# A change to a kernel

A Trainium2 kernel in Tile for eight cores. Each change is traced through the code before it is run; then its result is given, and at the end why.

## The inputs

From the reference program:

~~~python
kernel_name = 'mk_xattn_seq_d2_seqx_r2_06daf4'
~~~

The reference program's inputs, by name, type and shape, before any split over the cores:

~~~text
x: bfloat16 [8, 512, 1024]
ctx_2048: bfloat16 [8, 512, 1024]
L0_xattn_Wq: bfloat16 [64, 512]
L0_xattn_bq: bfloat16 [64]
L0_xattn_Wk: bfloat16 [64, 512]
L0_xattn_bk: bfloat16 [64]
L0_xattn_Wv: bfloat16 [512, 512]
L0_xattn_bv: bfloat16 [512]
L1_xattn_theta_w: bfloat16 [256, 512]
L1_xattn_theta_b: bfloat16 [256]
L1_xattn_phi_w: bfloat16 [256, 512]
L1_xattn_phi_b: bfloat16 [256]
L1_xattn_g_w: bfloat16 [256, 512]
L1_xattn_g_b: bfloat16 [256]
L1_xattn_w_w: bfloat16 [512, 256]
L1_xattn_w_b: bfloat16 [512]
L1_xattn_bn_gamma: bfloat16 [512]
L1_xattn_bn_beta: bfloat16 [512]
L1_xattn_bn_mean: bfloat16 [512]
L1_xattn_bn_var: bfloat16 [512]
~~~

## The kernel

This version passes the check below.

~~~python
from concourse import bass, mybir
from concourse.libnrt import (
    PhysicalAddress,
    get_dma_mask_from_physical,
    logical_to_physical_core_id,
)
from concourse.masks import make_identity
BF = mybir.dt.bfloat16
F32 = mybir.dt.float32
ACT = mybir.ActivationFunctionType
ALU = mybir.AluOpType
AX = mybir.AxisListType
PSUM = bass.MemoryType.PSUM
ET = mybir.EngineType
W = 256
NCH = 1024 // W
NB = 4
NS = 2
def input_shard_spec():
    s = (("core_a", "core_b", "hbm"), None, None)
    return {"x": s, "ctx_2048": s}
class Op:
    def __init__(self, name, engs, deps, emit, slot=None, reads=None, pin=None):
        self.name, self.engs, self.emit, self.slot, self.pin = name, engs, emit, slot, pin
        self.deps = list(deps)
        self.users = []
        self.readers = []
        self.prio = None
        self.reads = reads
        if reads is not None:
            reads.readers.append(self)
            self.deps.append(reads)
        for d in self.deps:
            if isinstance(d, Op):
                d.users.append(self)
class Plan:
    def __init__(self):
        self.ops = []
        self.by = {}
    def add(self, name, engs, deps, emit, **kw):
        op = Op(name, engs, deps, emit, **kw)
        self.ops.append(op)
        self.by[name] = op
        return op
    @staticmethod
    def pe_scale(t):
        return 1.63 if t < 5.0 else 0.82 if t < 8.4 else 1.0
    def schedule(self, order):
        for i, n in enumerate(order):
            self.by[n].prio = float(i)
        assert all(o.prio is not None for o in self.ops if "PE" in o.engs), [
            o.name for o in self.ops if "PE" in o.engs and o.prio is None
        ]
        def prio(o):
            if o.prio is None:
                o.prio = min([prio(u) for u in o.users], default=1e6) - 0.01
            return o.prio
        for o in self.ops:
            prio(o)
        free = {"PE": 0.6, "DVE": 0.5, "ACT": 3.6, "POOL": 8.0}
        slots = {"b": [[0.0, None] for _ in range(NB)], "s": [[0.0, None] for _ in range(NS)]}
        todo = list(self.ops)
        fin, out = {}, []
        def ready(o, e):
            t = 0.0
            for d in o.deps:
                if isinstance(d, Op):
                    if d not in fin:
                        return None
                    f, de = fin[d]
                    lat = 0.0 if (de == "PE" and e == "PE") else 0.2 if de == "PE" else 0.13
                    t = max(t, f + lat)
                else:
                    t = max(t, d)
            if o.slot:
                best = None
                for k, (ft, owner) in enumerate(slots[o.slot]):
                    if owner is not None:
                        if any(r not in fin for r in owner.readers):
                            continue
                        ft = max([fin[r][0] + 0.13 for r in owner.readers], default=fin[owner][0])
                    if best is None or ft < best[0]:
                        best = (ft, k)
                if best is None:
                    return None
                o.cand = best[1]
                t = max(t, best[0])
            return t
        while todo:
            best = None
            for e in free:
                rs = [(r, o) for o in todo if e in o.engs for r in (ready(o, e),) if r is not None]
                if not rs:
                    continue
                t0 = max(free[e], min(r for r, _ in rs))
                eps = 0.02 if e == "PE" else 0.08
                r, o = min(((r, o) for r, o in rs if r <= t0 + eps), key=lambda x: x[1].prio)
                st = max(r, free[e])
                if best is None or st < best[0]:
                    best = (st, e, o)
            assert best, [o.name for o in todo]
            st, e, o = best
            dur = o.engs[e]
            if len(o.engs) > 1:
                for e2, d2 in o.engs.items():
                    s2 = max(free[e2], ready(o, e2))
                    if s2 + d2 < st + dur - 1e-9:
                        st, e, dur = s2, e2, d2
            if o.slot:
                ready(o, e)
                slots[o.slot][o.cand][1] = o
                o.place = o.cand
            if e == "PE":
                dur *= self.pe_scale(st)
            free[e] = st + dur
            fin[o] = (st + dur, e)
            todo.remove(o)
            out.append((st, len(out), o, e))
        out.sort(key=lambda x: x[:2])
        return out
def kernel(tc, ins, outs):
    nc = tc.nc
    with (
        tc.tile_pool(name="wp", bufs=1) as wp,
        tc.tile_pool(name="ps", bufs=1, space=PSUM) as ps,
    ):
        with tc.manual_schedule(engines={ET.PE, ET.Activation, ET.DVE, ET.Pool, ET.SP}):
            och = compute(nc, ins, wp, ps)
        gather(tc, wp, och, outs[0])
def compute(nc, ins, wp, ps):
    pe, act, dve, pool, sp = nc.tensor, nc.scalar, nc.vector, nc.gpsimd, nc.sync
    ENG = {"PE": pe, "ACT": act, "DVE": dve, "POOL": pool}
    def sb(shape, dt, name):
        return wp.tile(shape, dt, name=name)
    x2 = [sb([128, 4, 256], BF, f"x2_{j}") for j in range(4)]
    x1 = [sb([128, 4, 256], BF, f"x1_{j}") for j in range(4)]
    x2r = ins["ctx_2048"][0].rearrange("(t p) n -> p t n", p=128)
    x1r = ins["x"][0].rearrange("(t p) n -> p t n", p=128)
    wv = [sb([128, 4, 256], BF, f"wv{h}") for h in range(2)]
    wvr = ins["L0_xattn_Wv"].rearrange("(t p) c -> p t c", p=128)
    wqk = sb([128, 512], BF, "wqk")
    va = sb([32, 128], BF, "va")
    vb = sb([32, 128], BF, "vb")
    warm = sb([128, 512], BF, "warm")
    dve.memset(warm[:], 0.0)
    dve.memset(va[:], 0.0)
    dve.memset(vb[:], 0.0)
    at = {}
    clock = [1.3]
    def load(q, key, dst, src, dur):
        q.dma_start(out=dst, in_=src)
        clock[0] += dur
        at[key] = clock[0] + 1.0
    def load_x(q, n, dst, src, j):
        load(q, f"{n}_{j}", dst[j][:], src[:, :, j * 256 : (j + 1) * 256], 0.8)
    def load_w(q, n, key, t, c):
        w = sb([128, t, c], BF, "w_" + n)
        load(q, n, w[:], ins[key].rearrange("(t p) c -> p t c", p=128), 0.8)
        return w
    wphi = load_w(sp, "wphi", "L1_xattn_phi_w", 2, 512)
    wg = load_w(act, "wg", "L1_xattn_g_w", 2, 512)
    load_x(sp, "x2", x2, x2r, 0)
    for i, key in enumerate(("L0_xattn_bq", "L0_xattn_bk")):
        load(act, "va", va[i : i + 1, 0:64], ins[key].rearrange("(t p) -> t p", t=1), 0.01)
    load(act, "va", va[2:6, :], ins["L1_xattn_bn_var"].rearrange("(t p) -> t p", p=128), 0.01)
    load_x(sp, "x2", x2, x2r, 1)
    load(sp, "wqk", wqk[0:64, :], ins["L0_xattn_Wq"][:, :], 0.2)
    load(sp, "wqk", wqk[64:128, :], ins["L0_xattn_Wk"][:, :], 0.2)
    load_x(sp, "x2", x2, x2r, 2)
    load_x(sp, "x2", x2, x2r, 3)
    load_x(sp, "x1", x1, x1r, 0)
    wth = load_w(sp, "wth", "L1_xattn_theta_w", 2, 512)
    load(sp, "wv0", wv[0][:], wvr[:, :, 0:256], 0.8)
    load(sp, "wv1", wv[1][:], wvr[:, :, 256:512], 0.8)
    ww = load_w(sp, "ww", "L1_xattn_w_w", 4, 256)
    for j in range(1, 4):
        load_x(sp, "x1", x1, x1r, j)
    at["va"] = 6.6
    ident = sb([128, 128], BF, "ident")
    make_identity(nc, ident[:])
    pgb = sb([128, 512], BF, "pgb")
    pool.dma_start(out=pgb[:, 0:256], in_=ins["L1_xattn_phi_b"][:].partition_broadcast(128))
    pool.dma_start(out=pgb[:, 256:512], in_=ins["L1_xattn_g_b"][:].partition_broadcast(128))
    rows = [
        ("L0_xattn_bv", 4), ("L1_xattn_theta_b", 2), ("L1_xattn_w_b", 4),
        ("L1_xattn_bn_gamma", 4), ("L1_xattn_bn_beta", 4), ("L1_xattn_bn_mean", 4),
    ]
    r0, vo = 0, {}
    for key, n in rows:
        pool.dma_start(out=vb[r0 : r0 + n, :], in_=ins[key].rearrange("(t p) -> t p", p=128))
        vo[key] = r0
        r0 += n
    plan = Plan()
    add = plan.add
    live = {}
    def bank(op, shape, dt):
        t = ps.tile(shape, dt, name=f"{op.slot}{op.place}_{op.name}", tag=f"{op.slot}{op.place}")
        live[op.name] = t
        return t
    def cp(e, d, s):
        if e is act:
            act.copy(d, s)
        else:
            e.tensor_copy(d, s)
    COPY = {"DVE": 0.6, "ACT": 0.48}
    COPYT = {"DVE": 0.34, "ACT": 0.48}
    pre = sb([128, 2], F32, "pre")
    act.activation(pre[:, 0:1], warm[:, 0:1], ACT.Sqrt)
    def group(name, deps, dur, shape, dt, mms, slot="b"):
        def emit(e, op):
            p = bank(op, shape, dt)
            mms(p)
        return add(name, {"PE": dur}, deps, emit, slot=slot)
    def evac(name, g, engs, f, deps=()):
        return add(name, engs, deps, lambda e, op: f(e, live[g.name]), reads=g)
    def warm_up(name, n):
        def mms(p):
            for _ in range(n):
                pe.matmul(p[:], warm[:, 0:128], warm[:], start=True, stop=True)
        group(name, [], 0.263 * n, [128, 512], F32, mms)
    def transposes(name, deps, srcs, dst, extra=()):
        def mms(p):
            for i, s in enumerate(srcs):
                pe.transpose(p[:, i * 128 : (i + 1) * 128], s, ident[:])
        g = group(name, [2.7, *deps], 0.066 * len(srcs), [128, 128 * len(srcs)], BF, mms)
        def ev(e, p):
            src = p[:]
            if len(dst.shape) == 3:
                src = src.rearrange("p (a b) -> p a b", b=dst.shape[2])
            cp(e, dst, src)
        return evac(name + "e", g, COPYT, ev)
    warm_up("wu0", 6)
    def w_T(n, w, dst):
        return [
            transposes(
                f"{n}{t}", [at["w" + n[:-1]]],
                [w[:, o, (t + u) * 128 : (t + u + 1) * 128] for u in range(2) for o in range(2)],
                dst[:, t : t + 2, :],
            )
            for t in (0, 2)
        ]
    pgT = sb([128, 4, 512], BF, "pgT")
    pgTe = w_T("phiT", wphi, pgT[:, :, 0:256]) + w_T("gT", wg, pgT[:, :, 256:512])
    thT = sb([128, 4, 256], BF, "thT")
    thTe = w_T("thT", wth, thT[:])
    wqT = sb([128, 4, 2, 64], BF, "wqT")
    wkT = sb([128, 4, 64], BF, "wkT")
    def wqk_mms(p):
        for t in range(4):
            pe.transpose(p[:, t, :], wqk[:, t * 128 : (t + 1) * 128], ident[:])
    g = group("wqkT", [at["wqk"], 2.7], 0.264, [128, 4, 128], BF, wqk_mms)
    C64 = {"DVE": 0.25, "ACT": 0.27}
    wTe = {"k": evac("kTe", g, C64, lambda e, p: cp(e, wkT[:], p[:, :, 64:128]))}
    wTe["q"] = [
        evac(f"qTe{h}", g, C64, lambda e, p, h=h: cp(e, wqT[:, :, h, :], p[:, :, 0:64])) for h in range(2)
    ]
    vca = sb([128, 6], F32, "vca")
    inv = sb([128, 4], F32, "inv")
    dup = add("dup", {"DVE": 0.1}, [at["va"]], lambda e, op: dve.tensor_copy(va[0:2, 64:128], va[0:2, 0:64]))
    g = group("veca", [dup], 0.05, [128, 32], BF, lambda p: pe.transpose(p[:], va[:], ident[0:32, 0:32]))
    vcae = evac("vcae", g, {"DVE": 0.1}, lambda e, p: dve.tensor_copy(vca[:], p[:, 0:6]))
    i1 = add("inv1", {"DVE": 0.1}, [vcae], lambda e, op: dve.tensor_scalar(inv[:], vca[:, 2:6], 1e-5, None, ALU.add))
    def sqrt_exp(e, op):
        act.activation(inv[:], inv[:], ACT.Sqrt)
        act.activation(pre[:, 1:2], warm[:, 0:1], ACT.Exp)
    i2 = add("sqrt", {"ACT": 1.5}, [i1], sqrt_exp)
    i3 = add("inv3", {"DVE": 0.1}, [i2], lambda e, op: dve.reciprocal(inv[:], inv[:]))
    vcb = sb([128, 22], F32, "vcb")
    sc = sb([128, 4], F32, "sc")
    cst = sb([128, 4], F32, "cst")
    wws = sb([128, 4, 256], BF, "wws")
    def col(key, i=0, n=1):
        return vcb[:, vo[key] + i : vo[key] + i + n]
    g = group("vecb", [13.0], 0.05, [128, 32], BF, lambda p: pe.transpose(p[:], vb[:], ident[0:32, 0:32]))
    vcbe = evac("vcbe", g, {"DVE": 0.1}, lambda e, p: dve.tensor_copy(vcb[:], p[:, 0:22]))
    bvc = sb([128, 4], BF, "bvc")
    bvce = evac("bvce", g, {"DVE": 0.1}, lambda e, p: dve.tensor_copy(bvc[:], p[:, 0:4]))
    thb = sb([128, 2], F32, "thb")
    def thbv(p):
        for o in range(2):
            for t in range(4):
                pe.matmul(
                    p[:, o : o + 1], thT[:, t, o * 128 : (o + 1) * 128], bvc[:, t : t + 1], start=t == 0, stop=t == 3
                )
    g = group("thbv", [bvce, *thTe], 0.4, [128, 2], F32, thbv)
    thbe = evac("thbe", g, {"DVE": 0.1},
                lambda e, p: dve.tensor_add(thb[:], p[:], col("L1_xattn_theta_b", 0, 2)), [vcbe])
    def fold(e, op):
        pool.tensor_mul(sc[:], col("L1_xattn_bn_gamma", 0, 4), inv[:])
        pool.tensor_sub(cst[:], col("L1_xattn_w_b", 0, 4), col("L1_xattn_bn_mean", 0, 4))
        pool.tensor_mul(cst[:], cst[:], sc[:])
        pool.tensor_add(cst[:], cst[:], col("L1_xattn_bn_beta", 0, 4))
        pool.tensor_add(cst[:], cst[:], col("L0_xattn_bv", 0, 4))
        pool.tensor_scalar(sc[:], sc[:], 1.0 / 1024, None, ALU.mult)
        for t in range(4):
            pool.tensor_scalar(wws[:, t, :], ww[:, t, :], sc[:, t : t + 1], 1.0, ALU.mult, ALU.mult)
    fo = add("fold", {"POOL": 2.6}, [vcbe, i3, at["ww"]], fold)
    wT = sb([128, 2, 512], BF, "wT")
    wTe2 = [
        transposes(f"wT{t}", [fo], [wws[:, o, t * 128 : (t + 1) * 128] for o in range(4)], wT[:, t, :])
        for t in range(2)
    ]
    K = sb([128, 512], BF, "K")
    Q = sb([128, 1024], BF, "Q")
    def qk_evac(dst, bi):
        def ev(e, p):
            if e is act:
                act.activation(dst, p[:], ACT.Identity, bias=vca[:, bi : bi + 1])
            else:
                dve.tensor_scalar(dst, p[:], vca[:, bi : bi + 1], None, ALU.add)
        return ev
    QKC = {"DVE": 0.4, "ACT": 0.36}
    Ke, Qe = [], []
    for h in range(2):
        def kmm(p, h=h):
            for t in range(4):
                for u in range(2):
                    pe.matmul(
                        p[u * 64 : u * 64 + 64, :], wkT[:, t, :], x2[h + 2 * u][:, t, :], start=t == 0, stop=t == 3
                    )
        g = group(f"K{h}", [at["x2_3"], wTe["k"]], 0.63, [128, 256], F32, kmm)
        Ke.append(evac(f"K{h}e", g, QKC, qk_evac(K[:, h * 256 : (h + 1) * 256], 1), [vcae]))
    for h in range(4):
        def qmm(p, h=h):
            for t in range(4):
                pe.matmul(
                    p[:], wqT[:, t, :, :].rearrange("p a b -> p (a b)"), x1[h][:, t, :], start=t == 0, stop=t == 3
                )
        g = group(f"Q{h}", [at[f"x1_{h}"], *wTe["q"]], 0.53, [128, 256], F32, qmm)
        Qe.append(evac(f"Q{h}e", g, QKC, qk_evac(Q[:, h * 256 : (h + 1) * 256], 0), [vcae]))
    PG = sb([128, 8, 512], BF, "PG")
    def xt(j, t):
        return x2[j // 2][:, t, (j % 2) * 128 : (j % 2) * 128 + 128]
    PGe = []
    for j in range(8):
        def pgmm(p, j=j):
            for t in range(4):
                pe.matmul(p[:], xt(j, t), pgT[:, t, :], start=t == 0, stop=t == 3)
        g = group(f"PG{j}", [at[f"x2_{j // 2}"], *pgTe], 1.05, [128, 512], F32, pgmm)
        PGe.append(evac(f"PG{j}e", g, {"DVE": 0.61}, lambda e, p, j=j: dve.tensor_add(PG[:, j, :], p[:], pgb[:]), [9.5]))
    PT = sb([128, 8, 1024], BF, "PT")
    PTe = []
    for i in range(8):
        P = sb([128, 1024], BF, f"P{i}")
        nm, sm, rs = (sb([128, 1], F32, f"{n}{i}") for n in ("nm", "sm", "rs"))
        dg = sb([128, 128], BF, f"dg{i}")
        def smm(s, i=i):
            for h in range(2):
                lo = 64 * h
                pe.matmul(
                    s[:, h * 512 : (h + 1) * 512], Q[lo : lo + 64, i * 128 : (i + 1) * 128],
                    K[lo : lo + 64, :], start=True, stop=True,
                )
        g = group(f"S{i}", [*Ke, Qe[i // 2]], 0.37, [128, 1024], F32, smm, slot="s")
        mx = evac(f"mx{i}", g, {"DVE": 1.14},
                  lambda e, s, nm=nm: dve.tensor_reduce(nm[:], s[:], AX.X, ALU.max, negate=True))
        ex = evac(f"ex{i}", g, {"ACT": 1.1},
                  lambda e, s, P=P, nm=nm, sm=sm: act.activation(P[:], s[:], ACT.Exp, bias=nm[:], accum_out=sm[:]),
                  [mx])
        def diag(e, op, rs=rs, sm=sm, dg=dg):
            dve.reciprocal(rs[:], sm[:])
            dve.tensor_scalar(dg[:], ident[:], rs[:], None, ALU.mult)
        d = add(f"D{i}", {"DVE": 0.37}, [ex], diag)
        res = []
        for h in range(2):
            def tmm(p, h=h, P=P, dg=dg):
                for j in range(4):
                    m = h * 4 + j
                    pe.matmul(p[:, j, :], P[:, m * 128 : (m + 1) * 128], dg[:], start=True, stop=True)
            g = group(f"T{i}{h}", [d], 0.264, [128, 4, 128], F32, tmm)
            res.append(evac(f"T{i}{h}e", g, COPY,
                            lambda e, p, h=h, i=i: cp(e, PT[:, h * 4 : h * 4 + 4, i * 128 : (i + 1) * 128], p[:])))
        PTe.append(res)
    MT = sb([128, 2, 256], BF, "MT")
    MTe = []
    for t in range(2):
        def mmm(p, t=t):
            for j in range(8):
                pe.matmul(
                    p[:], PG[:, j, 256 + t * 128 : 256 + (t + 1) * 128], PG[:, j, 0:256], start=j == 0, stop=j == 7
                )
        g = group(f"M{t}", PGe, 1.05, [128, 256], F32, mmm)
        MTe.append(evac(f"M{t}e", g, {"DVE": 0.33, "ACT": 0.27}, lambda e, p, t=t: cp(e, MT[:, t, :], p[:])))
    BT = sb([128, 2, 512], BF, "BT")
    BTe = []
    for t in range(2):
        def bmm(p, t=t):
            for u in range(2):
                pe.matmul(p[:], MT[:, u, t * 128 : (t + 1) * 128], wT[:, u, :], start=u == 0, stop=u == 1)
        g = group(f"B{t}", [*MTe, *wTe2], 0.53, [128, 512], F32, bmm)
        BTe.append(evac(f"B{t}e", g, COPY, lambda e, p, t=t: cp(e, BT[:, t, :], p[:])))
    F = sb([128, 2, 512], BF, "F")
    Fe = []
    for o in range(2):
        def fmm(p, o=o):
            for h in range(2):
                for t in range(4):
                    pe.matmul(
                        p[:, h * 256 : (h + 1) * 256], thT[:, t, o * 128 : (o + 1) * 128], wv[h][:, t, :],
                        start=t == 0, stop=t == 3,
                    )
        g = group(f"F{o}", [*thTe, at["wv1"]], 1.05, [128, 512], F32, fmm)
        Fe.append(evac(f"F{o}e", g, COPY, lambda e, p, o=o: cp(e, F[:, o, :], p[:])))
    ET_ = sb([128, 4, 512], BF, "ET")
    Ee = []
    for t in range(4):
        def emm(p, t=t):
            for u in range(2):
                pe.matmul(p[:], F[:, u, t * 128 : (t + 1) * 128], BT[:, u, :], start=u == 0, stop=False)
            for o in range(4):
                pe.matmul(
                    p[:, o * 128 : (o + 1) * 128], wv[t // 2][:, o, (t % 2) * 128 : (t % 2) * 128 + 128], ident[:],
                    start=False, stop=o == 3,
                )
        g = group(f"E{t}", [*Fe, *BTe], 0.8, [128, 512], F32, emm)
        Ee.append(evac(f"E{t}e", g, COPY, lambda e, p, t=t: cp(e, ET_[:, t, :], p[:])))
    VT = sb([128, 8, 512], BF, "VT")
    VTe = []
    for j in range(8):
        def vmm(p, j=j):
            for t in range(4):
                pe.matmul(p[:], xt(j, t), ET_[:, t, :], start=t == 0, stop=t == 3)
        g = group(f"V{j}", Ee, 1.05, [128, 512], F32, vmm)
        VTe.append(evac(f"V{j}e", g, COPY, lambda e, p, j=j: cp(e, VT[:, j, :], p[:])))
    och = [sb([128, 4, W], BF, f"och{k}") for k in range(NCH)]
    for k in range(NCH):
        th = sb([128, 2, W], BF, f"th_{k}")
        the = []
        for o in range(2):
            def thm(p, o=o, k=k):
                for t in range(4):
                    pe.matmul(p[:], thT[:, t, o * 128 : (o + 1) * 128], x1[k][:, t, :], start=t == 0, stop=t == 3)
            def thev(e, p, o=o, th=th):
                if e is act:
                    act.activation(th[:, o, :], p[:], ACT.Identity, bias=thb[:, o : o + 1])
                else:
                    dve.tensor_scalar(th[:, o, :], p[:], thb[:, o : o + 1], None, ALU.add)
            g = group(f"th{k}{o}", [at[f"x1_{k}"], *thTe], 0.53, [128, W], F32, thm)
            the.append(evac(f"the{k}{o}", g, {"DVE": 0.4, "ACT": 0.36}, thev, [thbe]))
        for c in range(4):
            def om(p, k=k, c=c, th=th):
                for o in range(2):
                    pe.matmul(p[:], BT[:, o, c * 128 : (c + 1) * 128], th[:, o, :], start=o == 0, stop=False)
                for j in range(8):
                    pe.matmul(
                        p[:], VT[:, j, c * 128 : (c + 1) * 128], PT[:, j, k * W : (k + 1) * W],
                        start=False, stop=j == 7,
                    )
            def oe(e, p, k=k, c=c):
                dve.scalar_tensor_tensor(
                    out=och[k][:, c, :], in0=p[:], scalar=cst[:, c : c + 1], in1=x1[k][:, c, :],
                    op0=ALU.add, op1=ALU.add,
                )
            g = group(f"o{k}{c}", [*VTe, *the, *BTe, *PTe[2 * k], *PTe[2 * k + 1]], 1.32, [128, W], F32, om)
            evac(f"oe{k}{c}", g, {"DVE": 0.4}, oe, [fo]).prio = 0.0
    def T(i):
        return [f"T{i}0", f"T{i}1"]
    order = ["wu0", "phiT0", "phiT2", "gT0", "gT2", "PG0", "PG1", "wqkT", "veca", "PG2", "PG3", "PG4", "PG5"]
    order += ["K0", "K1", "Q0", "S0", "PG6", "PG7", "thT0", "thT2", "S1", "vecb", "F0", "F1", "wT0", "wT1"]
    order += ["M0", "M1", "B0", "B1", "thbv", *T(0), *T(1), "E0", "E1", "E2", "E3", "th00", "th01"]
    order += ["Q1"] + [f"V{j}" for j in range(8)]
    for k in range(NCH):
        n = k + 1
        fill = [[], [], [], []]
        if n < NCH:
            fill = [
                [f"S{2 * n}", f"S{2 * n + 1}"],
                [f"th{n}0", f"T{2 * n}0"],
                [f"T{2 * n}1", f"th{n}1", f"T{2 * n + 1}0"],
                [f"T{2 * n + 1}1"] + [f"Q{n + 1}"] * (n + 1 < NCH),
            ]
        for c in range(4):
            order += [f"o{k}{c}", *fill[c]]
    for st, _, op, e in plan.schedule(order):
        op.emit(ENG[e], op)
    return och
def gather(tc, wp, och, out):
    nc = tc.nc
    pieces = [(k, c, 1, ((1, 8),)) for k in range(NCH - 1) for c in range(4)]
    pieces += [(NCH - 1, c, 1, ((1, 4), (4, 8))) for c in range(3)] + [(NCH - 1, 3, 1, ((1, 4), (4, 6), (6, 8)))]
    bufs = []
    for i, (k, c, n, groups) in enumerate(pieces):
        for lo, hi in groups:
            bufs.append((i, lo, hi, wp.tile([128, hi - lo, n * W], BF, name=f"in{i}_{lo}")))
    with tc.collective(
        replica_groups=[list(range(8))], shared_outs=[b[3][:] for b in bufs], sems=len(bufs)
    ) as cc:
        for arm in tc.SwitchCoreId([ET.Pool, ET.SP], n=512):
            rank = arm.logical % 8
            base = arm.logical - rank
            me = int(arm) % 128
            phys = [logical_to_physical_core_id(base + r, arm.node_id_4, trn_type="TRN2") for r in range(8)]
            masks = [get_dma_mask_from_physical(p, phys[0]) for p in phys]
            cnt = [bin(m).count("1") for m in masks]
            def view(b, k, c, n):
                return out[b][c * 128 : (c + n) * 128, k * W : (k + 1) * W].rearrange("(t p) n -> p t n", p=128)
            if rank:
                assert phys[rank] == me
                dst = PhysicalAddress.from_phys(phys[0], node_id=arm.node_id_4)
                for j, (i, lo, hi, buf) in enumerate(bufs):
                    k, c, n, _ = pieces[i]
                    if lo <= rank < hi:
                        cc.remote_dma(
                            buf[:, rank - lo, :], och[k][:, c : c + n, :].rearrange("p t n -> p (t n)"),
                            remote_sem=cc.sems[j], pid=dst.pnc, routing_id=dst.rid, dma_engine_mask=masks[rank],
                        )
            else:
                cc.wait_entry_barrier(synchronizes=[])
                done = -1
                for j, (i, lo, hi, buf) in enumerate(bufs):
                    k, c, n, _ = pieces[i]
                    if i != done:
                        nc.sync.dma_start(out=view(0, k, c, n), in_=och[k][:, c : c + n, :])
                        done = i
                    cc.wait_inc(cc.sems[j], sum(cnt[lo:hi]), acquire=[buf[:]])
                    if n == 1:
                        nc.sync.dma_start(
                            out=out[lo:hi, c * 128 : (c + 1) * 128, k * W : (k + 1) * W].rearrange("r p n -> p r n"),
                            in_=buf[:],
                        )
                    else:
                        for r in range(lo, hi):
                            nc.sync.dma_start(
                                out=view(r, k, c, n), in_=buf[:, r - lo, :].rearrange("p (t n) -> p t n", t=n)
                            )
~~~

## The check

Each version is built for the chip and then run in the instruction-level simulator with its race detector on. The run must end, and the outputs must be finite and agree with the reference within bounds. A version can fail by a data race, a semaphore race, a deadlock, NaN or inf, wrong values, a read of memory that it has not written, or a refusal by the build. The simulator fills memory that was never written with NaN and refuses most reads of bytes that still belong to an earlier tile. Tile gives a tile its slot at its first write; tiles of one tag take their slots in the order in which the code first writes them, while other ready work may be reordered; a deadlock over slots is found when the kernel is built. The race detector takes semaphore waits and drains, with what follows from them, as order. Queue order serves between TensorE's matmuls and transposes, except in the row-tile case below; on another engine it does not order a compute instruction's write after an earlier compute instruction's read, whatever the distance. It also counts as data races, when nothing orders them, two engines on one PSUM bank and 32-partition quadrant, reads included; two matmuls from different row tiles of one tiling mode into one bank and quadrant; and two Pool instructions in which different Q7 cores both read or both write the same 16 partitions, the cores being counted from each operand's start partition. A wait on an engine's compute instruction covers its earlier compute instructions. Most reads of SBUF or PSUM bytes last written under another tensor's name are refused, padding included.

## Change 1, to the kernel above

~~~diff
--- before.py
+++ after.py
@@ -57,7 +57,7 @@
             return o.prio
         for o in self.ops:
             prio(o)
-        free = {"PE": 0.6, "DVE": 0.5, "ACT": 3.6, "POOL": 8.0}
+        free = {"PE": 0.6, "DVE": 0.5, "ACT": 3.6, "POOL": 8.0, "NET": 0.0}
         slots = {"b": [[0.0, None] for _ in range(NB)], "s": [[0.0, None] for _ in range(NS)]}
         todo = list(self.ops)
         fin, out = {}, []
@@ -125,19 +125,20 @@
         tc.tile_pool(name="ps", bufs=1, space=PSUM) as ps,
     ):
         with tc.manual_schedule(engines={ET.PE, ET.Activation, ET.DVE, ET.Pool, ET.SP}):
-            och = compute(nc, ins, wp, ps)
+            och = compute(tc, ins, wp, ps)
         gather(tc, wp, och, outs[0])
-def compute(nc, ins, wp, ps):
+def compute(tc, ins, wp, ps):
+    nc = tc.nc
     pe, act, dve, pool, sp = nc.tensor, nc.scalar, nc.vector, nc.gpsimd, nc.sync
-    ENG = {"PE": pe, "ACT": act, "DVE": dve, "POOL": pool}
+    ENG = {"PE": pe, "ACT": act, "DVE": dve, "POOL": pool, "NET": None}
     def sb(shape, dt, name):
         return wp.tile(shape, dt, name=name)
     x2 = [sb([128, 4, 256], BF, f"x2_{j}") for j in range(4)]
     x1 = [sb([128, 4, 256], BF, f"x1_{j}") for j in range(4)]
     x2r = ins["ctx_2048"][0].rearrange("(t p) n -> p t n", p=128)
     x1r = ins["x"][0].rearrange("(t p) n -> p t n", p=128)
-    wv = [sb([128, 4, 256], BF, f"wv{h}") for h in range(2)]
-    wvr = ins["L0_xattn_Wv"].rearrange("(t p) c -> p t c", p=128)
+    wvo = sb([64, 512], BF, "wvo")
+    wvc = sb([128, 4, 64], BF, "wvc")
     wqk = sb([128, 512], BF, "wqk")
     va = sb([32, 128], BF, "va")
     vb = sb([32, 128], BF, "vb")
@@ -170,14 +171,17 @@
     load_x(sp, "x2", x2, x2r, 3)
     load_x(sp, "x1", x1, x1r, 0)
     wth = load_w(sp, "wth", "L1_xattn_theta_w", 2, 512)
-    load(sp, "wv0", wv[0][:], wvr[:, :, 0:256], 0.8)
-    load(sp, "wv1", wv[1][:], wvr[:, :, 256:512], 0.8)
     ww = load_w(sp, "ww", "L1_xattn_w_w", 4, 256)
     for j in range(1, 4):
         load_x(sp, "x1", x1, x1r, j)
     at["va"] = 6.6
     ident = sb([128, 128], BF, "ident")
     make_identity(nc, ident[:])
+    pid = pool.partition_id()
+    mine_rows = bass.ds(pid * 64, 64)
+    pool.dma_start(out=wvo[:], in_=ins["L0_xattn_Wv"][mine_rows, :])
+    pool.dma_start(out=wvc[:], in_=ins["L0_xattn_Wv"].rearrange("(t p) c -> p t c", p=128)[:, :, mine_rows])
+    at["wvs"] = 10.0
     pgb = sb([128, 512], BF, "pgb")
     pool.dma_start(out=pgb[:, 0:256], in_=ins["L1_xattn_phi_b"][:].partition_broadcast(128))
     pool.dma_start(out=pgb[:, 256:512], in_=ins["L1_xattn_g_b"][:].partition_broadcast(128))
@@ -389,31 +393,40 @@
                 pe.matmul(p[:], MT[:, u, t * 128 : (t + 1) * 128], wT[:, u, :], start=u == 0, stop=u == 1)
         g = group(f"B{t}", [*MTe, *wTe2], 0.53, [128, 512], F32, bmm)
         BTe.append(evac(f"B{t}e", g, COPY, lambda e, p, t=t: cp(e, BT[:, t, :], p[:])))
-    F = sb([128, 2, 512], BF, "F")
-    Fe = []
-    for o in range(2):
-        def fmm(p, o=o):
-            for h in range(2):
-                for t in range(4):
-                    pe.matmul(
-                        p[:, h * 256 : (h + 1) * 256], thT[:, t, o * 128 : (o + 1) * 128], wv[h][:, t, :],
-                        start=t == 0, stop=t == 3,
-                    )
-        g = group(f"F{o}", [*thTe, at["wv1"]], 1.05, [128, 512], F32, fmm)
-        Fe.append(evac(f"F{o}e", g, COPY, lambda e, p, o=o: cp(e, F[:, o, :], p[:])))
+    mine = sb([128, 6, 64], BF, "mine")
+    every = sb([128, 8, 6, 64], BF, "every")
+    def fmm(p):
+        for o in range(2):
+            for t in range(4):
+                pe.matmul(p[:, o, :], thT[:, t, o * 128 : (o + 1) * 128], wvc[:, t, :], start=t == 0, stop=t == 3)
+    g = group("F", [*thTe, at["wvs"]], 0.35, [128, 2, 64], F32, fmm)
+    f1 = evac("Fe", g, {"DVE": 0.25, "ACT": 0.27}, lambda e, p: cp(e, mine[:, 0:2, :], p[:]))
+    def wmm(p):
+        for t in range(4):
+            pe.transpose(p[:, t, :], wvo[:, t * 128 : (t + 1) * 128], ident[0:64, 0:64])
+    g = group("wvT", [at["wvs"]], 0.2, [128, 4, 64], BF, wmm)
+    f2 = evac("wvTe", g, {"DVE": 0.25, "ACT": 0.27}, lambda e, p: cp(e, mine[:, 2:6, :], p[:]))
+    def share(e, op):
+        with tc.collective(replica_groups=[list(range(8))], shared_outs=[every[:]], sems=1) as cc:
+            (recv,) = cc.sems
+            ev, mi = every[:].rearrange("p r a b -> p r (a b)"), mine[:].rearrange("p a b -> p (a b)")
+            cc.remote_dma_broadcast_einops(ev, mi, remote_sem=recv, repeat="R p f -> S p R f")
+            cc.wait_inc(recv, 16, acquire=[every[:]])
+    bc = add("bc", {"POOL": 0.3}, [f1, f2], share)
+    land = add("land", {"NET": 8.5}, [bc], lambda e, op: None)
     ET_ = sb([128, 4, 512], BF, "ET")
     Ee = []
     for t in range(4):
         def emm(p, t=t):
             for u in range(2):
-                pe.matmul(p[:], F[:, u, t * 128 : (t + 1) * 128], BT[:, u, :], start=u == 0, stop=False)
-            for o in range(4):
-                pe.matmul(
-                    p[:, o * 128 : (o + 1) * 128], wv[t // 2][:, o, (t % 2) * 128 : (t % 2) * 128 + 128], ident[:],
-                    start=False, stop=o == 3,
-                )
-        g = group(f"E{t}", [*Fe, *BTe], 0.8, [128, 512], F32, emm)
-        Ee.append(evac(f"E{t}e", g, COPY, lambda e, p, t=t: cp(e, ET_[:, t, :], p[:])))
+                pe.matmul(p[:], every[:, 2 * t : 2 * t + 2, u, :], BT[:, u, :], start=u == 0, stop=u == 1)
+        def ee(e, p, t=t):
+            dve.tensor_add(
+                ET_[:, t, :].rearrange("p (r i) -> p r i", r=8), p[:].rearrange("p (r i) -> p r i", r=8),
+                every[:, :, 2 + t, :],
+            )
+        g = group(f"E{t}", [land, *BTe], 0.53, [128, 512], F32, emm)
+        Ee.append(evac(f"E{t}e", g, {"DVE": 0.61}, ee))
     VT = sb([128, 8, 512], BF, "VT")
     VTe = []
     for j in range(8):
@@ -456,7 +469,7 @@
     def T(i):
         return [f"T{i}0", f"T{i}1"]
     order = ["wu0", "phiT0", "phiT2", "gT0", "gT2", "PG0", "PG1", "wqkT", "veca", "PG2", "PG3", "PG4", "PG5"]
-    order += ["K0", "K1", "Q0", "S0", "PG6", "PG7", "thT0", "thT2", "S1", "vecb", "F0", "F1", "wT0", "wT1"]
+    order += ["K0", "K1", "Q0", "S0", "PG6", "PG7", "thT0", "thT2", "wvT", "F", "S1", "vecb", "wT0", "wT1"]
     order += ["M0", "M1", "B0", "B1", "thbv", *T(0), *T(1), "E0", "E1", "E2", "E3", "th00", "th01"]
     order += ["Q1"] + [f"V{j}" for j in range(8)]
     for k in range(NCH):
~~~

### Trace

1. The diff, hunk by hunk.
 - `free` gains an engine `"NET"`.
 - `compute` takes `tc`, and `ENG["NET"]` is None.
 - The two `wv` tiles become `wvo` [64, 512] and `wvc` [128, 4, 64].
 - The two SP loads of `wv` go. A Pool `partition_id` and two Pool DMAs with a dynamic slice `bass.ds(pid * 64, 64)` arrive, with `at["wvs"] = 10.0`.
 - `F0`/`F1` become one group `F` of 64 columns. Group `wvT` is new. Both are evacuated into `mine` [128, 6, 64].
 - `share` broadcasts `mine` into `every` [128, 8, 6, 64] with one semaphore, and `land` models the delay.
 - `E` has two matmuls and a DVE add in place of six matmuls and a copy.
 - The order lists `wvT` and `F`, and drops `F0` and `F1`.

2. Scheduler. Could `NET` break it? `land` has one engine, so the branch for several engines is skipped. It has no slot. The priority assertion covers PE ops only. `land` takes its priority from the `E` groups and `bc` from `land`. `ENG["NET"]` is None, and the lambda ignores its arguments. Each of `E0..E3` depends on `land`, and `land` on `bc`, so sorting by start time emits the share before the reads. The names "F" and "wvT" are both registered and both listed. Every PE op still has a priority.

3. Removed names. `wv`, `wvr`, `at["wv1"]`, the old `F` tile and the list `Fe` had uses only in the removed F and E blocks. `thbv` uses `thT` and `bvc`, and the theta groups use `thT` and `x1`. Nothing printed still reads a removed name.

4. Slices at pid 0, 3 and 7. `wvo` takes rows 0:64, 192:256 and 448:512. `wvc` takes the same range as columns, as [128, 4, 64] from the `(t p) c -> p t c` view. 7*64+64 = 512, so the last core ends at the edge of a 512 by 512 matrix. Both tiles are written in full: `wvo` on its 64 partitions, `wvc` on 128. No dtype cast arises if the inputs are bf16 as the previous loads took them. Pool computes the offset and issues the DMAs on its own queue. `at["wvs"]` is only a model time; does anything real order `fmm` after the load? The reads name `wvc[:, t, :]` and `wvo[:, ...]`, the written tiles, so access tracking places the waits.

5. Group `F`. For o = 0, t = 0..3 accumulate into `p[:, 0, :]`; then o = 1 starts in `p[:, 1, :]`. The tile is 2*64*4 = 512 bytes, inside one bank. The Trainium skill's PSUM page says a start clears the bits of the whole bank but not the data. Does the start at o = 1, t = 0 spoil o = 0? That group ended at t = 3 and receives no later accumulation, so its values stay. Contraction is over 128 partitions of `thT` and `wvc`, giving F[o*128+m, pid*64+i].

6. Group `wvT`. Each transpose reads `wvo[:, t*128:(t+1)*128]`, [64, 128], with `ident[0:64, 0:64]`, into a bf16 [128, 64]. Each run is 64 elements, even, starting at a multiple of 128 bytes, which fits the paired writing of 2-byte transposes described by the same page. The total is 512 bytes. The result is Wv[pid*64+i, t*128+m].

7. `mine`. `Fe` writes indices 0:2 and `wvTe` indices 2:6; together all 6*64 elements. `bc` depends on both in the plan, and its DMA reads `mine[:]`, so data dependencies cover both writers even if one runs on ACT and the other on DVE.

8. The share. `ev` is [128, 8, 384] and `mi` [128, 384]. The pattern `R p f -> S p R f` places source R's [p, f] at index R of every destination, which agrees with the shape of `ev`. Does 16 equal the full count? In `gather` a send counts the bits of its engine mask. With eight destinations sharing 16 DMA engines, each destination gets two increments from each source, and 8*2 = 16. That is the sum over all sources, so the wait passes only with everything landed. How the broadcast helper divides the engines is not printed; the constant agrees with that division.

9. Could a peer write `every` too early? `every` has its own name and only this one use; no earlier local access exists. The tile is in `shared_outs`, and the wait acquires `every[:]` before later reads. This collective asks for one semaphore; the later gather asks for `len(bufs)` semaphores. The readiness handshake is inside `tc.collective`, not printed.

10. Deadlock. If the wait sits on Pool, `fold` may stand behind it. Does any core's send need `fold`? `bc` needs `F` and `wvT`, which need `thT`, `wvc`, `wvo` and free b slots. The users of those slots ahead of them, such as PG, K, Q and the transposes, do not depend on `fold` or on `E`. So every core reaches its send without hearing from another, apart from the entry handshake. `fold` then runs, followed by `wT`, B and E. No cycle appears.

11. E indexing. For t = 0 the stationary operand is `every[:, 0:2, u, :]`, columns 0:128 of F; for t = 2 it is ranks 4:6, columns 256:384; for t = 3 ranks 6:8, columns 384:512. This matches the old `F[:, u, t*128:(t+1)*128]`. It has partition dimension 128 and free pattern 2 by 64 with a step of 384 elements, where the earlier stationary operand was flat. Is that legal? The step fits the 16-bit field of the SBUF page, and dim 0 alone carries partitions. 128 columns result.

12. The add. The old identity matmuls gave column o*128+p = Wv[o*128+p, t*128+m]. The new one gives column r*64+i = every[m, r, 2+t, i] = Wv[r*64+i, t*128+m]. These are the same. `p[:]` is fp32 PSUM, `every` bf16 SBUF, so only one input is in PSUM, and DVE may read it. The start at u = 0 and stop at u = 1 are complete. Rounding still occurs once, into bf16 `ET_`.

13. Space. Out go 4096 + 2048 bytes; in come 1024 + 512 + 768 + 6144. Growth is 2304 bytes per partition, small. PSUM tags are unchanged.

14. Weighing. Indices, ranks, counts and dependencies all agree. The riskiest new access is the PE read of `every`, closed by `cc.wait_inc(recv, 16, acquire=[every[:]])`. What remains open is unprinted builder behaviour: a collective inside the manual schedule, and the two-dimensional stationary pattern. The forecast is a pass.

Verdict before the run: it passes the check (chance of passing: 69 in 100).

### Result

The version was refused by the build.

~~~text
AssertionError: matmul: the stationary operand (lhsT) lowers to [[3072, 128], [384, 2], [1, 64]], which must be a [K, M] pattern with exactly one free dimension (got 3 dims including the partition dim); slice or rearrange lhsT so its free dims merge (the compiler back end: "RHS AP can only have one free dimension")
~~~

## Trying a fix

The message refuses a stationary operand that lowers to [[3072, 128], [384, 2], [1, 64]]. A row of `every` [128, 8, 6, 64] holds 3072 elements, one rank holds 6*64 = 384, and the slice `2 * t : 2 * t + 2` takes 2 ranks of 64. The operand is therefore `every[:, 2 * t : 2 * t + 2, u, :]` in `emm`, which the change put in place of a flat slice of `F`. Its 2 free dims cannot merge, since 384 is not 64. A repair has to give each matmul one run of 64 columns. One matmul per rank, written to its own 64 output partitions as `kmm` does, supplies that and leaves the broadcast's layout alone. The other printed stationary operands are flat or merge, `wqT` included.

~~~diff
--- before.py
+++ after.py
@@ -419,6 +419,10 @@
     for t in range(4):
         def emm(p, t=t):
-            for u in range(2):
-                pe.matmul(p[:], every[:, 2 * t : 2 * t + 2, u, :], BT[:, u, :], start=u == 0, stop=u == 1)
+            for r in range(2):
+                for u in range(2):
+                    pe.matmul(
+                        p[r * 64 : r * 64 + 64, :], every[:, 2 * t + r, u, :], BT[:, u, :],
+                        start=u == 0, stop=u == 1,
+                    )
         def ee(e, p, t=t):
             dve.tensor_add(
~~~

Each stationary operand now lowers to [[3072, 128], [1, 64]]. The two ranks fill partitions 0 to 63 and 64 to 127, so each start clears only its own quadrants, and both matmuls span all 128 rows, so no row tiles differ. Tags, counts and indices stay. The remaining risk is what the early refusal hid: the collective inside the manual schedule, the dynamic Pool loads, and the broadcast helper with its count of 16. Chance of passing: 72 in 100.

The patched version passed the check.

The pass confirms that per-rank operands of 64 columns build and that the share, its count of 16 and the Pool loads pass the check; nothing ran on a chip. The patch cures the fault. It gives up 128-column operands: each E group issues four matmuls instead of two, under an unchanged modelled 0.53. "A repair has to give each matmul one run of 64 columns" is too narrow: one free dimension suffices, and a merged 128 also qualifies.

## Why change 1 failed

The rule comes from the message: a matmul's stationary operand must be a [K, M] pattern with exactly one free dimension. Two free dims of more than one element each merge into one only where the outer step equals the inner step times the inner count.

Before the change the operand was `F[:, u, t * 128 : (t + 1) * 128]`. `F` had been computed locally with its columns side by side, so every slice of it was one contiguous run. The gathered tile keeps each rank's columns apart.

On a chip. The build refuses this version, so no program exists and nothing reaches a chip.

The trace in hindsight. Step 11 met the fault and closed it wrongly. It asked "Is that legal?" and answered with "The step fits the 16-bit field". That limit concerns a step's size, not how many free dimensions a stationary operand may have; the latter was assumed. Every stationary operand in the passing kernel lowers to one free dimension. The Q group even flattens `wqT[:, t, :, :].rearrange("p a b -> p (a b)")`, which works because its step of 64 merges. Step 14 named the two-dimensional pattern as open and still forecast a pass.

Step 8 derived 16 from engine masks. The settled count is that this repeat broadcast, into the tile `every`, adds 2 per sender, and 8*2 = 16; the total stands, and the patched version passed with it. Step 10 allows for a wait on Pool; `cc.wait_inc` itself by default holds no engine, and this core's later accesses to `every` wait. Step 3 says the removed names were used only in the F and E blocks; `wv` and `wvr` also stood in the two SP loads, which the change removes too, so its conclusion stands.

To carry over. When a change feeds a matmul's stationary operand from a gathered or interleaved tile, write out the lowered steps and counts and check that the free dimensions merge into one.
